# A change to a kernel

A Trainium2 kernel in raw Bass. Each change is traced through the code before it is run; then its result is given, and at the end why.

## The inputs

From the reference program:

~~~python
kernel_name = 'mk_decoder_postln_d1_seqx_r8_62f7e4'
~~~

The reference program's inputs, by name, type and shape:

~~~text
x: float32 [32, 128, 128]
ctx_1024: float32 [32, 128, 128]
mask_BxS2_ik1: int32 [32, 128]
L0_attn_ln1_g: float32 [128]
L0_attn_ln1_b: float32 [128]
L0_attn_ln2_g: float32 [128]
L0_attn_ln2_b: float32 [128]
L0_attn_ln3_g: float32 [128]
L0_attn_ln3_b: float32 [128]
L0_attn_w_pot: float32 [128, 2]
L0_attn_b_pot: float32 [2]
L0_attn_w_bk: float32 [2, 128]
L0_attn_b_bk: float32 [128]
L0_attn_w_qkv: float32 [128, 1536]
L0_attn_b_qkv: float32 [1536]
L0_attn_w_out: float32 [512, 128]
L0_attn_b_out: float32 [128]
L0_attn_w_ff1: float32 [128, 512]
L0_attn_b_ff1: float32 [512]
L0_attn_w_ff2: float32 [512, 128]
L0_attn_b_ff2: float32 [128]
L0_xattn_Wq: float32 [128, 128]
L0_xattn_bq: float32 [128]
L0_xattn_Wk: float32 [128, 128]
L0_xattn_bk: float32 [128]
L0_xattn_Wv: float32 [128, 128]
L0_xattn_bv: float32 [128]
L0_xattn_Wo: float32 [128, 128]
L0_xattn_bo: float32 [128]
L0_ffn_Wr: float32 [8, 128]
L0_ffn_W1: float32 [8, 512, 128]
L0_ffn_b1: float32 [8, 512]
L0_ffn_W2: float32 [8, 128, 512]
L0_ffn_b2: float32 [8, 128]
~~~

## The kernel

This version passes the check below. Parts that the changes do not touch are left out, as marked.

~~~python
from contextlib import ExitStack
import numpy as np
import concourse.bass as bass
from concourse import mybir
F32 = mybir.dt.float32
BF16 = mybir.dt.bfloat16
U32 = mybir.dt.uint32
F32R = mybir.dt.float32r
I32 = mybir.dt.int32
ALU = mybir.AluOpType
ACT = mybir.ActivationFunctionType
AX = mybir.AxisListType
P = 128
SEQS = 32
T = 4
G = SEQS // T
# ... lines 17 to 24 left out
TOPK = 2
TILES = SEQS * TOPK + EXP - 1
# ... lines 27 to 30 left out
PADS = EXP + TILES - SEQS * TOPK
REGION = (SEQS + TILES - SEQS * TOPK + 1) * P
# ... lines 33 to 54 left out
NB = 8
# ... lines 56 to 60 left out
BANK_FIRST.update((name, BANK[name]) for name in ("kf", "cv", "xh3T"))
# ... lines 62 to 68 left out
def bass_decoder(nc, A):
    ctx = ExitStack()
    with ctx:
        def sb(name, shape, dt=F32):
            return ctx.enter_context(nc.sbuf_tensor(name, shape, dt))
        def sem(name):
            return ctx.enter_context(nc.semaphore(name))
        bank = [ctx.enter_context(nc.psum_tensor(f"bank{n}", [P, 512], F32)) for n in range(NB)]
        x_all = sb("x_all", [P, SEQS + 2 * T, P])
        ident = sb("ident", [P, P])
        antid = sb("antid", [P, P])
        tri = sb("tri", [P, P])
        after = sb("after", [P, P])
# ... lines 82 to 124 left out
        xb_rows = [sb(f"xb_rows{k}", [P, T, RW]) for k in range(TOPK)]
        home_all = sb("home_all", [P, SEQS, TOPK], U32)
# ... lines 127 to 161 left out
        S = sb("S", [2 * SEQS, CN + 1, 4])
# ... lines 163 to 190 left out
        stats, mv, vare, rstd = (
            [sb(f"{name}_{n}", [P, T] + dims) for n in range(4)]
            for name, dims in (("stats", [6]), ("mv", [2]), ("vare", []), ("rstd", [])))
# ... lines 194 to 206 left out
        cT = [sb(f"cT{n}", [P, XC, P]) for n in range(2)]
        rsum = sb("rsum", [P, T, XH])
        cx = sb("cx", [P, T, XH, XD])
        cxT = sb("cxT", [P, GT])
        xb = xb_rows[0][:, :, 0:P]
        top8 = sb("top8", [P, T, 8])
        lg = sb("lg", [P, T, EXP])
        top_i = sb("top_i", [P, T, 8], U32)
        top_f = sb("top_f", [P, T, TOPK])
        onehot = sb("onehot", [P, T, TOPK, EXP], BF16)
        chosen = sb("chosen", [P, T, EXP], BF16)
        below = sb("below", [P, T])
        ratio = sb("ratio", [P, T])
        wsum, wrec = sb("wsum", [P, T]), sb("wrec", [P, T])
        places = sb("places", [P, T, EXP])
        picked = sb("picked", [P, T, TOPK, EXP])
        slot_f = sb("slot_f", [P, T, TOPK])
        slot_u = sb("slot_u", [P, T, TOPK], U32)
        rows_sb = v_sb[:, :, :].rearrange("p t n -> p (t n)")[:, 0:ROWS * RW].rearrange("p (r n) -> p r n", n=RW)
        xt = [rows_sb[:, n, 0:P] for n in range(ROWS)]
        tag = [rows_sb[:, n, P:RW] for n in range(ROWS)]
        xtT = [xnT[:, n * P:(n + 1) * P] for n in range(2)]
        w1c = [qT[:, :, :].rearrange("p a n -> p (a n)")[:, n * (FF + FC):(n + 1) * (FF + FC)]
               for n in range(2)]
        hx = [hT[:, :, n * P:(n + 1) * P] for n in range(2)]
        ysb = [xa[:, n, :] for n in range(UNROLL)]
        begun, begun_w = (kT[0:1, n, 0:(EXP - 1) * TILES].rearrange("p (e j) -> p e j", e=EXP - 1)
                          for n in range(2))
# ... lines 235 to 240 stand in the diff
            for name, dims in (("mvc", [2]), ("varec", []), ("rstdc", []), ("shiftc", [])))
        own = [xab[:, n, :] for n in range(UNROLL)]
        rest_ctx, ctx = ctx, ctx.enter_context(ExitStack())
        qr, kr = sb("qr", [P, XC, GT], F32R), sb("kr", [P, XC, GT], F32R)
        ctx.close()
        ctx = rest_ctx
        w2_t = sb("w2_t", [P, EXP, FC, P])
        full = [sem(f"bank{n}_full") for n in range(NB)]
        free = [sem(f"bank{n}_drained") for n in range(NB)]
        pre_loaded = sem("pre_loaded")
        pot_loaded = sem("pot_loaded")
        xT_loaded = [sem(f"xT_loaded{q}") for q in range(4)]
        ones_ready = sem("ones_ready")
        experts_loaded = sem("experts_loaded")
        x_loaded = [sem(f"x_loaded{q}") for q in range(4)]
        weights_loaded = sem("weights_loaded")
        ctx_loaded = sem("ctx_loaded")
        mask_loaded, maskb_ready = sem("mask_loaded"), sem("maskb_ready")
        pool_const = sem("pool_const")
        wpotg_ready, wpotc_ready = sem("wpotg_ready"), sem("wpotc_ready")
        wmean_mm, potbias_mm, potbias_ready = sem("wmean_mm"), sem("potbias_mm"), sem("potbias_ready")
        lnb_ready, cols_ready = sem("lnb_ready"), sem("cols_ready")
        bn1_ready, mv1_ready, vare1_ready, rstd1_ready = (
            sem("bn1_ready"), sem("mv1_ready"), sem("vare1_ready"), sem("rstd1_ready"))
        zpos_mm, zlink = sem("zpos_mm"), sem("zlink")
        z_ready, zln_ready, gamma_ready = sem("z_ready"), sem("zln_ready"), sem("gamma_ready")
        abs_done, exp_done = sem("abs_done"), sem("exp_done")
        drow_mm, scan_link, frac_ready, den_mm, green_ready = (
            sem("drow_mm"), sem("scan_link"), sem("frac_ready"), sem("den_mm"), sem("green_ready"))
        folded = sem("folded")
        bias_mm, bias_ready = sem("bias_mm"), sem("bias_ready")
        xbk_ready = sem("xbk_ready")
        x1_part = sem("x1_part")
        cumg_ready = sem("cumg_ready")
        sum_ready, bn_ready, mv_ready, vare_ready, rstd_ready, xn_ready = (
            [sem(f"{name}{n}") for n in range(4)]
            for name in ("sum_ready", "bn_ready", "mv_ready", "vare_ready", "rstd_ready", "xn_ready"))
        w2_loaded = sem("w2_loaded")
        rows_issued, rows_landed = sem("rows_issued"), sem("rows_landed")
        x1b_ready, xf_ready, xsum_ready, xab_ready = (
            sem("x1b_ready"), sem("xf_ready"), sem("xsum_ready"), sem("xab_ready"))
        high_ready = sem("high_ready")
        rsum_ready = sem("rsum_ready")
        below_ready, ratio_ready, route_link = sem("below_ready"), sem("ratio_ready"), sem("route_link")
        places_ready = sem("places_ready")
        chosen_ready, slot_ready = sem("chosen_ready"), sem("slot_ready")
        xb_copied = sem("xb_copied")
        scattered, xb_free = sem("scattered"), sem("xb_free")
        table_link, table_ready = sem("table_link"), sem("table_ready")
        padded, ends_ready = sem("padded"), sem("ends_ready")
        x_in = [sem(f"x_in{n}") for n in range(ROWS)]
        y_out = [sem(f"y_out{n}") for n in range(UNROLL)]
        turned, turned_copied = sem("turned"), sem("turned_copied")
        w1_in, h_mm, gelu_done, y_mm, y_added = (
            sem("w1_in"), sem("h_mm"), sem("gelu_done"), sem("y_mm"), sem("y_added"))
# ... lines 296 to 301 stand in the diff
            sem("rstdc_ready"), sem("outc_ready"))
        stored = [sem(f"stored{n}") for n in range(2)]
        dve_held, pool_held, sp_held = sem("dve_held"), sem("pool_held"), sem("sp_held")
        own_ready, y_drained = sem("own_ready"), sem("y_drained")
        LN3, LN2, LNA, LNB = range(4)
        xs = nc.dram_tensor("expert_in", (EXP * REGION + GT * TOPK, RW), F32, kind="Internal").ap()
        ys = nc.dram_tensor("expert_out", (SEQS * P * TOPK + PADS * P, P), F32, kind="Internal").ap()
        def nth(g, name):
            b = bank_of(g, name)
            if g is None:
                return NTH_FIRST[name]
            return g * PER_GROUP[b] + (FIRST[b] + (NTH_LAST if isinstance(g, int) else NTH)[name])
        def take(pe, g, name):
            b = bank_of(g, name)
            pe.wait_ge(free[b], nth(g, name) + 1)
            return bank[b]
        def filled(eng, g, name):
            b = bank_of(g, name)
            eng.wait_ge(full[b], nth(g, name) + 1)
            return bank[b]
        def drained(eng, g, name):
            eng.wait_ge(free[bank_of(g, name)], nth(g, name) + 2)
        def settled(eng, g, name):
            b = BANK[name]
            assert PER_GROUP[b] - NTH[name] == FIRST[b] - NTH_FIRST[name]
            eng.wait_ge(free[b], g * PER_GROUP[b] + (NTH_FIRST[name] + 2))
        def pad(eng, experts):
            for e in experts:
                n_pad = 1 if e < EXP - 1 else TILES - SEQS * TOPK + 1
# ... lines 331 to 336 stand in the diff
        POT_LOADS = [
            (w_pot[:, :], A["w_pot"]), (ln1_g[:, :], A["ln1_g"]), (ln1_b[:, :], A["ln1_b"]),
            (b_pot[:, :], A["b_pot"]),
        ]
        PRE_LOADS = [
            (ident[:, :], A["ident"]), (antid[:, :], A["antid"]), (fold_id[:, :], A["fold_id"]),
            (b_bk_bc[:, :], A["b_bk"].broadcast_to([P, P])), (tri[:, :], A["tri"]),
        ]
        LOADS = [
            (after[:, :], A["after"]), (future[:, :], A["future"]),
            (pos_only[:, :], A["pos_only"]),
            (ln2_g[:, :], A["ln2_g"]), (ln2_b[:, :], A["ln2_b"]),
            (ln3_g[:, :], A["ln3_g"]), (ln3_b[:, :], A["ln3_b"]),
            (w_bk_bc[:, 0, :], A["w_bk"][0:1, :].broadcast_to([P, P])),
            (w_bk_bc[:, 1, :], A["w_bk"][1:2, :].broadcast_to([P, P])),
            (w_qkv[:, :], A["w_qkv"]), (b_qk[:, :], A["b_qk"]), (b_v_row[:, :], A["b_v"]),
            (w_out[:, :, :], A["w_out"]), (b_out_bc[:, :], A["b_out"].broadcast_to([P, P])),
            (w_ff1[:, :], A["w_ff1"]), (b_ff1[:, :], A["b_ff1"]), (w_ff2[:, :, :], A["w_ff2"]),
            (b_ff2_bc[:, :], A["b_ff2"].broadcast_to([P, P])),
            (wq_t[:, :], A["wq_t"]), (wk_t[:, :], A["wk_t"]),
            (bq_col[:, :], A["bq"]), (bk_col[:, :], A["bk"]),
            (q_ones[:, :], A["q_ones"]), (k_ones[:, :], A["k_ones"]),
            (place[:, :, :], A["place"]),
            (wv_t[:, :], A["wv_t"]), (wo_t[:, :], A["wo_t"]), (bv_col[:, :], A["bv"]),
            (bo_row[:, :], A["bo"]), (wr_t[:, :], A["wr_t"]),
            (iota_e[:, :], A["iota_e"].broadcast_to([P, EXP])), (iota_t[:, :], A["iota_t"]),
            (home_all[:, :, :], A["home"]),
            (slot_u[:, :, :], A["no_slot"]),
# ... lines 365 to 371 left out
        def _(sp):
            for q in range(4):
                part = slice(q * 2 * GT, (q + 1) * 2 * GT)
                sp.dma_start(x_all[:, 8 * q:8 * q + 8, :],
                             A["x"][:, 8 * q:8 * q + 8, :]).then_inc(x_loaded[q], 16)
                sp.dma_start(xT_all[:, part], A["xT"][:, part]).then_inc(xT_loaded[q], 16)
            for dst, src in PRE_LOADS:
                sp.dma_start(dst, src).then_inc(pre_loaded, 16)
            for dst, src in LOADS:
                sp.dma_start(dst, src).then_inc(weights_loaded, 16)
            def load_mask(at):
                sp.dma_start(mask_i[0:P:32, :], A["mask"][:, bass.ds(at, GT)].broadcast_to([4, GT])
                             ).then_inc(mask_loaded, 16)
            sp.wait_ge(green_ready, 1)
            def load_context(at):
                sp.dma_start(ctxT[:, :], A["ctxT"][:, bass.ds(at, GT)]).then_inc(ctx_loaded, 16)
                load_mask(at)
            load_context(0)
            with sp.Fori(0, G - 1) as g:
                filled(sp, g, f"ks{XC - 1}")
                load_context(g * GT + GT)
                sp.wait_ge(scattered, g * (16 * T * TOPK) + 16 * T * TOPK)
                sp.sem_inc(xb_free, 1)
            sp.wait_ge(scattered, 16 * SEQS * TOPK)
            sp.sem_inc(xb_free, 1)
            filled(sp, G - 1, "st3i3")
            drained(sp, G - 1, "mT3")
            sp.dma_start(w2_t[:, :, :, :], A["w2_t"]).then_inc(w2_loaded, 16)
            def row_of(j):
                return sp.value_load(tab[0:1, 1, j:j + 1], min_val=0, max_val=EXP * REGION - P)
            def row_in(j, row):
                if j == 0:
                    sp.wait_ge(padded, 16 * EXP)
                    sp.wait_ge(scattered, 16 * (SEQS + T) * TOPK)
                    sp.sem_inc(rows_landed, 1)
                if j >= ROWS:
                    sp.wait_ge(y_out[j % UNROLL], 16 * ((j - ROWS) // UNROLL + 1))
                    sp.sem_inc(sp_held, 1)
                sp.dma_start(rows_sb[:, j % ROWS, :], xs[bass.ds(row, P), :]).then_inc(x_in[j % ROWS], 16)
            sp.wait_ge(ends_ready, 1)
            pad(sp, range(0, EXP, 2))
            sp.wait_ge(table_ready, 1)
            early = [row_of(j) for j in range(4)]
            for j in range(TILES):
                row_in(j, early[j] if j < 4 else row_of(j))
            for n in range(UNROLL):
                sp.wait_ge(y_out[n], 16 * len(range(n, TILES, UNROLL)))
            both = ys[0:SEQS * P * TOPK, :].rearrange("(p s k) n -> p s (k n)", p=P, k=TOPK)
            def rows_back(g, first, last):
                return sp.dma_start(two_rows[g][:, first:last, :, :].rearrange("p t k n -> p t (k n)"),
# ... lines 422 to 428 stand in the diff
                sp.sem_inc(sp_held, 1)
                if g + 1 == G:
                    sp.wait_ge(rest_out, 1)
                sp.dma_start(A["out"][:, g * T:g * T + T, :], acc[g][:, :, :]).then_inc(stored[g % 2], 16)
            for n in range(2):
                sp.wait_ge(stored[n], 16 * (G // 2))
        @block.scalar
        def _(act):
            for dst, src in POT_LOADS:
                act.dma_start(dst, src).then_inc(pot_loaded, 16)
            act.wait_ge(z_ready, 1)
            nc.scalar.activation(zabs[:, :], zpot[:, 1, :], ACT.Abs).then_inc(abs_done, 1)
            act.wait_ge(abs_done, 1)
            nc.scalar.activation(zln[:, :], zabs[:, :], ACT.Exp, scale=-1.0).then_inc(exp_done, 1)
            act.wait_ge(exp_done, 1)
            nc.scalar.activation(zabs[:, :], zln[:, :], ACT.Ln, bias=1.0).then_inc(zln_ready, 1)
            act.wait_ge(weights_loaded, 16 * len(LOADS))
            act.wait_ge(ones_ready, 2)
            nc.scalar.activation(lnb_cols[:, 1, :], ones[:, :], ACT.Copy, scale=ln2_b[:, 0:1]).then_inc(cols_ready, 1)
            nc.scalar.activation(lnb_cols[:, 2, :], ones[:, :], ACT.Copy, scale=bv_col[:, 0:1]).then_inc(cols_ready, 1)
            for dst, src in EXPERT_LOADS:
                act.dma_start(dst, src).then_inc(experts_loaded, 16)
            nc.scalar.activation(w_out[:, :, :], w_out[:, :, :], ACT.Copy, scale=ETA).then_inc(folded, 1)
            nc.scalar.activation(wq_t[:, :], wq_t[:, :], ACT.Copy, scale=XSCALE).then_inc(folded, 1)
            nc.scalar.activation(place_r[:, :, :], place[:, :, :], ACT.Copy).then_inc(folded, 1)
            nc.scalar.activation(ident_b[:, :], ident[:, :], ACT.Copy).then_inc(folded, 1)
            nc.scalar.activation(future_b[:, :], future[:, :], ACT.Copy).then_inc(folded, 1)
            nc.scalar.activation(pos_only_b[:, :], pos_only[:, :], ACT.Copy).then_inc(folded, 1)
            nc.scalar.activation(tri_b[:, :], tri[:, :], ACT.Copy).then_inc(folded, 1)
# ... lines 458 to 467 left out
            def queries(g, p):
                drain(g, f"q{p}", qT[:, p, :], ACT.Identity, bias=bg_qk[:, p:p + 1])
            def high_part(g, name, bias):
                b = filled(act, g, name)
                nc.scalar.activation(high[:, :], b[:, :], ACT.Identity, bias=bias).then_inc(high_ready, 1)
# ... lines 473 to 476 left out
            def keys(g, p):
                drain(g, f"k{p}", kT[:, p, :], ACT.Identity, bias=bg_qk[:, PAIRS + p:PAIRS + p + 1])
            def heb_copy(g, t):
                drain(g, f"hpv{t}", hebT[t % 2][:, :, :].rearrange("p a n -> p (a n)"))
            def placed_keys(g, c):
                b = filled(act, g, f"ks{c}")
                nc.scalar.activation(kr[:, c, :], b[:, :], ACT.Identity, bias=k_ones[:, c:c + 1]
                                     ).then_inc(free[bank_of(g, f"ks{c}")], 1)
            def placed_queries(g, c):
                b = filled(act, g, f"qs{c}")
                nc.scalar.activation(qr[:, c, :], b[:, :], ACT.Identity, bias=q_ones[:, c:c + 1]
# ... lines 488 to 548 left out
                act.wait_ge(xn_ready[LNB], ln_nth(g, T - 1) + 1)
                nc.scalar.activation(xb_rows[1][:, :, 0:P], xb[:, :, :], ACT.Copy).then_inc(xb_copied, 1)
                act.wait_ge(below_ready, g + 1)
                nc.scalar.activation(ratio[:, :], below[:, :], ACT.Exp).then_inc(ratio_ready, 1)
                if not last:
                    drain(g, "xh3T", xnT[:, :])
                    keys_high(g)
                    context_values(g)
            with act.Fori(0, G - 1) as g:
                group(g)
            group(G - 1, True)
            act.wait_ge(ends_ready, 1)
            pad(act, range(EXP - 1, 0, -2))
            act.sem_inc(gelu_done, 2)
            def gelu(j):
                act.wait_ge(h_mm, j + 1 + 2)
                act.wait_ge(y_mm, j + 1)
                for c in range(FC):
                    ins = nc.scalar.activation(hx[j % 2][:, c, :], bank[2 + j % 2][:, c * P:(c + 1) * P], ACT.Gelu,
                                               bias=w1c[j % 2][:, FF + c:FF + c + 1])
                ins.then_inc(gelu_done, 1)
            def own_rows(j):
                act.wait_ge(x_in[j % ROWS], 16 * (j // ROWS + 1))
                nc.scalar.activation(own[j % UNROLL], xt[j % ROWS], ACT.Copy,
                                     scale=tag[j % ROWS][:, OWN - P:OWN - P + 1]).then_inc(own_ready, 1)
            act.sem_inc(own_ready, UNROLL)
            for j in range(TILES):
                gelu(j)
                own_rows(j)
# ... lines 578 to 584 stand in the diff
                last_norm(g)
        @block.gpsimd
        def _(pool):
            nc.gpsimd.memset(ones[:, :], 1.0).then_inc(ones_ready, 1)
            nc.gpsimd.memset(mean_w[:, :], 1.0 / P).then_inc(ones_ready, 1)
            nc.gpsimd.memset(minus_half[:, :], -0.5).then_inc(pool_const, 1)
            nc.gpsimd.memset(Y[:, 0:2, :, :, :], 0.0).then_inc(pool_const, 1)
            nc.gpsimd.memset(S[:, 0, :], 0.0).then_inc(pool_const, 1)
            nc.gpsimd.memset(vpad[:, :, :, :], 0.0).then_inc(pool_const, 1)
            nc.gpsimd.memset(ones_b[:, :], 1.0).then_inc(pool_const, 1)
            for k in range(TOPK):
                nc.gpsimd.memset(xb_rows[k][:, :, :], 0.0).then_inc(pool_const, 1)
            for n in range(2):
                nc.gpsimd.memset(negmax[n][:, :, :], 0.0).then_inc(pool_const, 1)
            nc.gpsimd.memset(mask_i[:, :], 0).then_inc(pool_const, 1)
            pool.wait_ge(pool_const, 10)
            nc.gpsimd.memset(Y[:, 0, 0, 0, :], 1.0).then_inc(pool_const, 1)
            nc.gpsimd.memset(Y[:, 1, 1, 0, :], 1.0).then_inc(pool_const, 1)
            nc.gpsimd.memset(S[:, 0, 2:3], 1.0).then_inc(pool_const, 1)
            nc.gpsimd.memset(vpad[:, :, :, XD:XD + 1], 1.0).then_inc(pool_const, 1)
            nc.gpsimd.memset(xb_rows[0][:, :, OWN:OWN + 1], 1.0).then_inc(pool_const, 1)
            for q in range(4):
                part = slice(8 * q, 8 * q + 8)
                pool.wait_ge(mv1_ready, q + 1)
                nc.gpsimd.tensor_scalar(rstd1[:, part], mv1[:, part, 1], EPS, None, ALU.add).then_inc(vare1_ready, 1)
                pool.wait_ge(vare1_ready, q + 1)
                nc.gpsimd.tensor_tensor(rstd1[:, part], rstd1[:, part], minus_half[:, part], ALU.pow
                                        ).then_inc(rstd1_ready, 1)
            nc.gpsimd.memset(x_all[:, SEQS:, :], 0.0).then_inc(folded, 1)
            def ln_scale(stage, k, t, n=1):
                last = ln_nth(k, t + n)
                pool.wait_ge(mv_ready[stage], last)
                pool.sem_inc(pool_held, 1)
# ... lines 618 to 630 left out
            def masks(k):
                pool.wait_ge(mask_loaded, k * 16 + 16)
                pool.sem_inc(pool_held, 1)
                nc.gpsimd.tensor_copy(mask_b[:, :], mask_i[:, :]).then_inc(maskb_ready, 1)
            def heb_residual(k, first=False):
                pool.wait_ge(sum_ready[LN2], ln_nth(k, T))
                if not first:
                    pool.wait_ge(sum_ready[LN3], ln_nth(k, 0))
                pool.sem_inc(pool_held, 1)
# ... lines 640 to 646 left out
            def group_sum(k):
                pool.wait_ge(xf_ready, k + 1)
                pool.wait_ge(sum_ready[LN3], ln_nth(k, T))
                pool.sem_inc(pool_held, 1)
                nc.gpsimd.tensor_tensor(xsum[:, :, :], xf[:, :, :], xheb[:, :, :], ALU.add
                                        ).then_inc(xsum_ready, 1)
            def row_out(t):
                for k in range(TOPK):
# ... lines 655 to 657 left out
            def rows_out():
                for t in range(T):
                    row_out(t)
                    pool.sem_inc(rows_issued, 1)
# ... lines 662 to 681 left out
            def group(g, last=False):
# ... lines 683 to 717 left out
                pool.sem_inc(pool_held, 1)
            with pool.Fori(0, G - 1) as g:
                group(g)
            group(G - 1, True)
            rows_out()
            def results_out(j):
                pool.wait_ge(y_added, j + 1 + 2)
                pool.sem_inc(pool_held, 1)
# ... lines 726 to 730 left out
            def last_scale(g):
                pool.wait_ge(mvc_ready, g * T + T)
                pool.sem_inc(pool_held, 1)
# ... lines 734 to 738 left out
            for g in range(G):
                last_scale(g)
        @block.vector
        def _(dve):
            nc.vector.memset(gamma[:, SEQS:], 0.0).then_inc(scan_link, 1)
            nc.vector.memset(green[:, :, SEQS:], 0.0).then_inc(scan_link, 1)
            def first_stats(q):
                dve.wait_ge(x_loaded[q], 16)
                for n in range(8 * q, 8 * q + 8):
                    nc.vector.bn_stats(st1[:, n, :], x_all[:, n, :]).then_inc(bn1_ready, 1)
# ... lines 749 to 762 left out
            nc.vector.tensor_tensor(w_potc[:, :], w_potg[:, :], bank[2][:, 0:2], ALU.subtract
# ... lines 764 to 767 left out
            nc.vector.tensor_copy(pot_bias[:, :], bank[3][:, 0:2]).then_inc(potbias_ready, 1)
# ... lines 769 to 775 left out
            nc.vector.tensor_tensor(
                zpot[:, :, :], bank[4][:, 0:2 * SEQS].rearrange("p (s a) -> p a s", a=2),
# ... lines 778 to 803 left out
            link(nc.vector.tensor_copy(d_row[:, :, :].rearrange("p a n -> p (a n)"), bank[5][0:rows, 0:2 * P]))
# ... lines 805 to 864 left out
            nc.vector.tensor_scalar(neg_id[:, :], ident[0:SEQS, 0:SEQS], -1.0, None, ALU.mult
# ... lines 866 to 869 left out
            nc.vector.tensor_tensor(bg_qk[:, :], bank[7][:, 0:2 * PAIRS], b_qk[:, :], ALU.add
                                    ).then_inc(bias_ready, 1)
            dve.wait_ge(bias_mm, 2)
            nc.vector.tensor_copy(bg_v[:, :], bank[2][:, :]).then_inc(bias_ready, 1)
            dve.wait_ge(bias_mm, 3)
            nc.vector.tensor_tensor(bg_ff1[:, :], bank[3][:, 0:FC], b_ff1[:, :], ALU.add).then_inc(bias_ready, 1)
            dve.wait_ge(bias_mm, 4)
            nc.vector.tensor_copy(bo_bc[:, :], bank[4][:, 0:P]).then_inc(bias_ready, 1)
            dve.wait_ge(den_mm, 1)
            link(nc.vector.tensor_copy(den[:, :, :].rearrange("p a s -> p (a s)"), bank[6][:, 0:2 * SEQS]))
# ... lines 880 to 886 left out
            def ln_stats(stage, k, t, src):
                dve.wait_ge(sum_ready[stage], ln_nth(k, t) + 1)
                nc.vector.bn_stats(stats[stage][:, t, :], src).then_inc(bn_ready[stage], 1)
            def ln_moments(stage, k, t):
                dve.wait_ge(bn_ready[stage], ln_nth(k, t) + 1)
                dve.sem_inc(dve_held, 1)
                nc.vector.bn_aggr(mv[stage][:, t, :], stats[stage][:, t, :]).then_inc(mv_ready[stage], 1)
# ... lines 894 to 947 left out
            def heb_sum(g, k, t):
# ... lines 949 to 954 left out
                dve.sem_inc(sum_ready[LN3], 1)
# ... lines 956 to 978 left out
            def group(g, last=False):
# ... lines 980 to 982 left out
                def residual_stats(stage, name, t, src):
                    drained(dve, g, name)
                    dve.sem_inc(sum_ready[stage], 1)
# ... lines 986 to 1072 left out
                for k in range(TOPK):
# ... lines 1074 to 1086 left out
                dve.sem_inc(dve_held, 1)
# ... lines 1088 to 1091 left out
                dve.sem_inc(dve_held, 1)
# ... lines 1093 to 1100 left out
                nc.vector.tensor_copy(top_f[:, :, :], top_i[:, :, 0:TOPK]).then_inc(route_link, 1)
                dve.wait_ge(route_link, g * 6 + 3)
                nc.vector.tensor_tensor(
                    onehot[:, :, :, :].rearrange("p t k e -> p (t k) e"),
                    iota_e[:, :].unsqueeze(1).broadcast_to([P, T * TOPK, EXP]),
                    top_f[:, :, :].rearrange("p t k -> p (t k)").unsqueeze(2).broadcast_to(
                        [P, T * TOPK, EXP]), ALU.is_equal).then_inc(route_link, 1)
# ... lines 1108 to 1126 left out
                for k in range(TOPK):
                    ins = nc.vector.tensor_tensor(picked[:, :, k, :], onehot[:, :, k, :], places[:, :, :],
# ... lines 1129 to 1138 left out
            with dve.Fori(0, G - 1) as g:
                group(g)
            group(G - 1, True)
# ... lines 1142 to 1146 left out
            drained(dve, G - 1, "rank")
# ... lines 1148 to 1172 left out
            dve.sem_inc(turned_copied, 2)
            dve.sem_inc(y_added, 2)
            dve.sem_inc(y_drained, 2)
            def turned_rows(j):
                dve.wait_ge(turned, j + 1 + UNROLL)
                dve.wait_ge(h_mm, j + 1)
                nc.vector.tensor_copy(xtT[j % 2], bank[j % 2][:, 0:P]).then_inc(turned_copied, 1)
# ... lines 1180 to 1185 left out
            def results(j, e):
# ... lines 1187 to 1189 left out
                nc.vector.tensor_tensor(ysb[j % UNROLL], bank[4 + j % 2][:, 0:P],
                                        b2_bc[:, bass.ds(e, 1), :].rearrange("p a n -> p (a n)"), ALU.add
                                        ).then_inc(y_drained, 1)
            def weighed(j):
                dve.wait_ge(own_ready, j + 1 + UNROLL)
                dve.wait_ge(y_drained, j + 1 + 2)
                nc.vector.scalar_tensor_tensor(
                    out=ysb[j % UNROLL], in0=ysb[j % UNROLL], scalar=tag[j % ROWS][:, GATE - P:GATE - P + 1],
                    in1=own[j % UNROLL], op0=ALU.mult, op1=ALU.add).then_inc(y_added, 1)
            dve.wait_ge(table_ready, 1)
            dve.wait_ge(experts_loaded, 16 * len(EXPERT_LOADS))
            experts = [expert_of(0), expert_of(1), expert_of(2)]
            weights(0, experts[0])
            weights(1, experts[1])
            turned_rows(0)
            turned_rows(1)
            for j in range(TILES):
                if j + 2 < TILES:
                    turned_rows(j + 2)
                    weights(j + 2, experts[j + 2])
                if j > 0:
                    weighed(j - 1)
                if j + 3 < TILES:
                    experts.append(expert_of(j + 3))
                results(j, experts[j])
            weighed(TILES - 1)
            def combine(g):
                if g == 0:
                    dve.wait_ge(y_back_part, 16)
# ... lines 1219 to 1231 stand in the diff
                    nc.vector.bn_aggr(mvc[g][:, t, :], stats[0][:, t, :]).then_inc(mvc_ready, 1)
            def shift(g):
                dve.wait_ge(rstdc_ready, g + 1)
                nc.vector.scalar_tensor_tensor(out=shiftc[g][:, :], in0=mvc[g][:, :, 0], scalar=-1.0,
                                               in1=rstdc[g][:, :], op0=ALU.mult, op1=ALU.mult
                                               ).then_inc(shiftc_ready, 1)
            for g in range(G):
                combine(g)
                if g:
# ... lines 1241 to 1247 stand in the diff
        @block.tensor
        def _(pe):
            mm = nc.tensor.matmul
            def fill(n, b=7):
                for _ in range(n):
                    mm(bank[b][:, 0:P], mean_w[:, :], ones[:, :], start=True, stop=True)
            def potentials(q):
                fill(1)
                pe.wait_ge(xT_loaded[q], 16)
                for n in range(8 * q, 8 * q + 8):
                    ins = mm(bank[4][:, 2 * n:2 * n + 2], xT_all[:, n * P:(n + 1) * P], w_potc[:, :],
                             start=True, stop=True)
                ins.then_inc(zpos_mm, 1)
            pe.wait_ge(ones_ready, 2)
            fill(25)
            pe.wait_ge(pot_loaded, 16 * len(POT_LOADS))
            pe.wait_ge(ones_ready, 2)
            pe.wait_ge(wpotg_ready, 1)
            mm(bank[2][:, 0:2], mean_w[:, :], w_potg[:, :], start=True, stop=True).then_inc(wmean_mm, 1)
            pe.wait_ge(lnb_ready, 1)
            mm(bank[3][:, 0:2], lnb_cols[:, 0, :], w_pot[:, :], start=True, stop=False)
            mm(bank[3][:, 0:2], ones[0:1, :], b_pot[:, :], start=False, stop=True).then_inc(potbias_mm, 1)
            pe.wait_ge(wpotc_ready, 1)
            for q in range(4):
                potentials(q)
            pe.wait_ge(pre_loaded, 16 * len(PRE_LOADS))
            pe.wait_ge(zlink, 4)
            for part in range(2):
                for way, perm in enumerate((ident, antid)):
                    last = mm(bank[5][SEQS * way:SEQS * way + SEQS, P * part:P * part + P],
# ... lines 1278 to 1280 left out
            for j in range(2 * PAIRS):
                last = mm(bank[7][:, j:j + 1], w_qkv[:, j * P:(j + 1) * P], ln2_b[:, :], start=True, stop=True)
            last.then_inc(bias_mm, 1)
            pe.wait_ge(cols_ready, 2)
            mm(bank[2][:, :], lnb_cols[:, 1, :], w_qkv[:, 2 * FF:3 * FF], start=True, stop=False)
            mm(bank[2][:, :], ones[0:1, :], b_v_row[:, :], start=False, stop=True).then_inc(bias_mm, 1)
            for j in range(FC):
                last = mm(bank[3][:, j:j + 1], w_ff1[:, j * P:(j + 1) * P], ln3_b[:, :], start=True, stop=True)
            last.then_inc(bias_mm, 1)
            mm(bank[4][:, 0:P], lnb_cols[:, 2, :], wo_t[:, :], start=True, stop=False)
            mm(bank[4][:, 0:P], ones[0:1, :], bo_row[:, :], start=False, stop=True).then_inc(bias_mm, 1)
# ... lines 1292 to 1297 left out
            for part in range(2):
                o = bank[6][:, SEQS * part:SEQS * part + SEQS]
                mm(o, frac[0:2 * SEQS, part, :], fold_id[:, :], start=True, stop=False)
                last = mm(o, d_row[0:SEQS, part, :], neg_id[:, :], start=False, stop=True)
# ... lines 1302 to 1304 left out
            for b in range(NB):
                pe.sem_inc(free[b], 1)
            def done(g, ins, name):
# ... lines 1308 to 1310 left out
            def spin(b, n, first=0):
                for _ in range(n):
                    mm(b[:, tile(first).start:], ident_b[:, :],
                       future_b[:, :].unsqueeze(1).broadcast_to([P, T - first, P]), start=True, stop=True)
            def turn(g, name, stage, k, src, spins=(0, 0, 0, 0), b=None):
                b = b or take(pe, g, name)
                for t in range(T):
                    spin(b, spins[t], t)
                    pe.wait_ge(xn_ready[stage], ln_nth(k, t) + 1)
                    ins = nc.tensor.transpose(b[:, tile(t)], src[:, t, :], ident[:, :])
                done(g, ins, name)
            def wide(g, name, lhsT, rhs):
                b = take(pe, g, name)
                done(g, mm(b[:, :], lhsT, rhs, start=True, stop=True), name)
            def decays(g, k):
                pe.wait_ge(cumg_ready, k + 1)
                b = take(pe, g, "decay")
                mm(b[:, :], after[:, :], cumg[:, :, :].rearrange("p t n -> p (t n)"), start=True, stop=True)
                for t in range(T):
                    ins = mm(b[:, tile(t)], ident_b[:, :], future_b[:, :], start=False,
                             stop=True, skip_group_check=True)
                done(g, ins, "decay")
# ... lines 1333 to 1345 left out
            def scores(g, t):
# ... lines 1347 to 1349 left out
                for p in range(PAIRS):
                    for r in range(2):
                        rows = slice(HD * r, HD * r + HD)
                        ins = mm(halves[r][:, tile(p)], kT[rows, p, tile(t)], qT[rows, p, tile(t)],
                                 start=True, stop=True)
                        if p == PAIRS - 1:
                            done(g, ins, f"at{t}r{r}")
# ... lines 1357 to 1359 left out
            def context_values(g):
                b = take(pe, g, "cv")
                for t in range(T):
                    ins = mm(b[:, tile(t)], ctxT[:, tile(t)], wv_t[:, :], start=True, stop=True)
                done(g, ins, "cv")
            def place_keys(g):
# ... lines 1366 to 1368 left out
                for part, rows in enumerate((high, low)):
                    for c in range(XC):
                        r = slice(32 * c, 32 * c + 32)
                        mm(b[c][:, :], place_r[r, 2 + part, :], rows[r, :], start=(part == 0), stop=False)
                for c in range(XC):
                    r = slice(32 * c, 32 * c + 1)
                    done(g, mm(b[c][:, :], pos_only_b[r, :], mask_b[r, :], start=False, stop=True), f"ks{c}")
            def place_queries(g):
                drained(pe, g, "qf")
                b = [take(pe, g, f"qs{c}") for c in range(XC)]
                for part, rows in enumerate((high, low)):
                    for c in range(XC):
                        r = slice(32 * c, 32 * c + 32)
                        ins = mm(b[c][:, :], place_r[r, part, :], rows[r, :], start=(part == 0), stop=(part == 1))
                        if part == 1:
                            done(g, ins, f"qs{c}")
            def weigh(g, t):
# ... lines 1386 to 1389 left out
                for p in range(PAIRS):
                    for r in range(2):
                        h = 2 * p + r
                        ins = mm(b[HD * r:HD * r + HD, tile(p)], v_sb[:, t, h * HD:(h + 1) * HD],
                                 at[t % 2][:, r, p, :], start=True, stop=True)
                done(g, ins, f"hpv{t}")
            def heb_out(g, t):
                drained(pe, g, f"hpv{t}")
                b = take(pe, g, f"wo{t}")
                for p in range(PAIRS):
                    ins = mm(b[:, 0:P], hebT[t % 2][:, p, :], w_out[:, p, :], start=(p == 0),
                             stop=(p == PAIRS - 1))
                done(g, ins, f"wo{t}")
# ... lines 1403 to 1405 left out
            spin(b, 6)
            pe.wait_ge(sum_ready[LN2], 1)
            spin(b, 6)
            pe.wait_ge(sum_ready[LN2], T)
            spin(b, 6)
# ... lines 1411 to 1431 left out
            def group(g, last=False):
                def max_scores(t):
# ... lines 1434 to 1436 left out
                    for c in range(XC):
                        for i in range(4):
                            rows = slice(32 * i, 32 * i + 32)
                            ins = mm(b[i][:, tile(c)], qr[rows, c, tile(t)], kr[rows, c, tile(t)],
                                     start=True, stop=True)
                            if c == XC - 1:
                                done(g, ins, f"mx{t}i{i}")
                def turn_max(t):
# ... lines 1445 to 1447 left out
                    done(g, nc.tensor.transpose(b[:, 0:P], negmax[t % 2][:, :, :].rearrange("p i n -> p (i n)"),
                                             ident[:, :]), f"mT{t}")
                def key_scores(t):
                    b = [take(pe, g, f"st{t}i{i}") for i in range(4)]
                    drained(pe, g, f"mT{t}")
                    for c in range(XC):
                        for i in range(4):
                            rows = slice(32 * i, 32 * i + 32)
                            ins = mm(b[i][:, tile(c)], kr[rows, c, tile(t)], qm[t % 2][rows, c, :],
                                     start=True, stop=True)
                            if c == XC - 1:
                                done(g, ins, f"st{t}i{i}")
                def attend(t):
# ... lines 1461 to 1465 left out
                    for c in range(XC):
                        for i in range(4):
                            ins = mm(b[32 * i:32 * i + 32, tile(c)], vpad[:, t, 4 * c + i, :],
                                     pT[t % 2][:, i, c, :], start=True, stop=True)
                    done(g, ins, f"xpv{t}")
                def turn_context(t):
                    drained(pe, g, f"xpv{t}")
                    b = take(pe, g, f"ctT{t}")
                    for c in range(XC):
                        ins = nc.tensor.transpose(b[:, tile(c)], cT[t % 2][:, c, :], ident[:, :])
                    done(g, ins, f"ctT{t}")
# ... lines 1477 to 1482 left out
                for t in range(T):
                    b = take(pe, g, f"ff2t{t}")
                    for c in range(FC):
                        if t == 0:
                            drained(pe, g, f"ff1c{c}")
                        ins = mm(b[:, 0:P], hT[:, c, tile(t)], w_ff2[:, c, :], start=(c == 0),
                                 stop=(c == FC - 1))
                    done(g, ins, f"ff2t{t}")
# ... lines 1491 to 1547 left out
                for t in range(T):
                    drained(pe, g, f"ctT{t}")
                    ins = nc.tensor.transpose(b[:, tile(t)], cx[:, t, :, :].rearrange("p h d -> p (h d)"),
                                              ident[:, :])
                done(g, ins, "cxT")
# ... lines 1553 to 1555 left out
                for t in range(T):
                    b = take(pe, g, f"xo{t}")
                    done(g, mm(b[:, 0:P], cxT[:, tile(t)], wo_t[:, :], start=True, stop=True), f"xo{t}")
# ... lines 1559 to 1568 left out
                for t in range(T):
                    ins = mm(b[:, t * EXP:(t + 1) * EXP], xnT[:, tile(t)], wr_t[:, :], start=True, stop=True)
                done(g, ins, "rl")
# ... lines 1572 to 1577 left out
                mm(b[:, 0:T * EXP], tri_b[:, :], chosen[:, :, :].rearrange("p t e -> p (t e)"), start=True,
                   stop=True)
                for t in range(T - 1):
                    later = T - 1 - t
                    mm(b[:, (t + 1) * EXP:T * EXP], ones_b[:, :],
                       chosen[:, t, :].unsqueeze(1).broadcast_to([P, later, EXP]), start=False, stop=True,
                       skip_group_check=True)
                for t in range(T):
                    ins = mm(b[:, T * EXP:T * EXP + EXP], ones_b[:, :], chosen[:, t, :], start=(t == 0),
                             stop=(t == T - 1))
                done(g, ins, "rank")
            with pe.Fori(0, G - 1) as g:
                group(g)
            group(G - 1, True)
            for b in range(NB):
                pe.wait_ge(free[b], (G - 1) * PER_GROUP[b] + FIRST[b] + LAST[b] + 1)
            spin(bank[7], 6)
            for n in range(T):
                pe.wait_ge(rows_issued, n + 1)
                spin(bank[7], 11)
            pe.wait_ge(rows_landed, 1)
            spin(bank[7], 6)
# ... lines 1600 to 1602 left out
            pe.sem_inc(turned, UNROLL)
            pe.sem_inc(h_mm, 2)
            pe.sem_inc(y_mm, 2)
            def turn_rows(j):
                pe.wait_ge(x_in[j % ROWS], 16 * (j // ROWS + 1))
                nc.tensor.transpose(bank[j % 2][:, 0:P], xt[j % ROWS], ident[:, :]).then_inc(turned, 1)
            def hidden(j):
                pe.wait_ge(w1_in, j + 1)
                for c in range(FC):
                    ins = mm(bank[2 + j % 2][:, c * P:(c + 1) * P], w1c[j % 2][:, c * P:(c + 1) * P],
                             xtT[j % 2], start=True, stop=True)
                ins.then_inc(h_mm, 1)
            def outputs(j):
                e = pe.value_load(tab[0:1, 0, j:j + 1], min_val=0, max_val=EXP - 1)
                if j + 1 == TILES:
                    pe.wait_ge(y_drained, j + 1)
                pe.wait_ge(gelu_done, j + 1 + 2)
                for c in range(FC):
                    ins = mm(bank[4 + j % 2][:, 0:P], hx[j % 2][:, c, :],
                             w2_t[:, bass.ds(e, 1), c, :].rearrange("p a n -> p (a n)"), start=(c == 0),
                             stop=(c == FC - 1))
                ins.then_inc(y_mm, 1)
            turn_rows(0)
            turn_rows(1)
            pe.wait_ge(turned_copied, 2 + 1)
            hidden(0)
            pe.wait_ge(turned_copied, 2 + 2)
            for j in range(TILES):
                if j + 2 < TILES:
                    turn_rows(j + 2)
# ... lines 1633 to 1638 stand in the diff
    c = np.ascontiguousarray
    head, d = np.divmod(np.arange(32), XD)
    place = np.zeros((XC, 32, 4, 4, 32), np.float32)
    for which, copies in enumerate(((0, 1), (2,), (0, 2), (1,))):
        for n in copies:
            place[:, np.arange(32), which, head, n * XD + d] = 1.0
    row_one = np.zeros((4, 32, XC), np.float32)
    row_one[:, 24, :] = 1.0
    k_one = np.zeros((4, 32, XC), np.float32)
    for n in range(XC):
        k_one[:, 28 + n, n] = 1.0
    pos = np.zeros((P, 4, 32), np.float32)
    pos[:, :, 24] = MASKED
    b = f["L0_attn_b_qkv"]
    return {
        "x": c(f["x"].transpose(1, 0, 2)), "xT": c(f["x"].reshape(SEQS * P, P).T),
        "ctxT": c(f["ctx_1024"].reshape(SEQS * P, P).T), "mask": c(f["mask_BxS2_ik1"].reshape(1, -1)),
        "w_pot": f["L0_attn_w_pot"], "b_pot": f["L0_attn_b_pot"].reshape(1, 2),
        "ln1_g": f["L0_attn_ln1_g"].reshape(P, 1), "ln1_b": f["L0_attn_ln1_b"].reshape(P, 1),
        "ln2_g": f["L0_attn_ln2_g"].reshape(P, 1), "ln2_b": f["L0_attn_ln2_b"].reshape(P, 1),
        "ln3_g": f["L0_attn_ln3_g"].reshape(P, 1), "ln3_b": f["L0_attn_ln3_b"].reshape(P, 1),
        "ident": np.eye(P, dtype=np.float32), "antid": c(np.eye(P, dtype=np.float32)[::-1]),
        "tri": (i128[:, None] <= i128[None, :]).astype(np.float32),
        "after": (i128[:, None] > i128[None, :]).astype(np.float32),
        "future": (i128[None, :] < i128[:, None]).astype(np.float32) * np.float32(FAR),
        "pos_only": pos.reshape(P, P), "place": place.reshape(P, 4, P),
        "fold_id": c(np.tile(np.eye(SEQS, dtype=np.float32), (2, 1))),
        "w_bk": f["L0_attn_w_bk"], "b_bk": f["L0_attn_b_bk"].reshape(1, P),
# ... lines 1667 to 1684 left out
        "home": c(np.arange(SEQS * P * TOPK, dtype=np.uint32).reshape(P, SEQS, TOPK)),
        "no_slot": c(np.arange(P * T * TOPK, dtype=np.uint32).reshape(P, T, TOPK) + EXP * REGION),
        "spare": c(np.pad((np.arange(PADS * P, dtype=np.uint32) + SEQS * P * TOPK)[:, None],
# ... lines 1688 to 1702 left out
~~~

## The check

Each version is built for the chip and then run in the instruction-level simulator with its race detector on. The run must end, and the outputs must be finite and agree with the reference within bounds. A version can fail by a data race, a semaphore race, a deadlock, NaN or inf, wrong values, a read of memory that it has not written, or a refusal by the build. The simulator fills memory that was never written with NaN and refuses most reads of bytes that still belong to an earlier tile.

## Change 1, to the kernel above

~~~diff
--- before.py
+++ after.py
@@ -235,6 +235,7 @@
         two_rows = [mix[:, m // 2, m % 2 * 2 * GT:(m % 2 + 1) * 2 * GT].rearrange(
             "p (t k n) -> p t k n", t=T, k=TOPK) for m in range(4)] + [
             x_all[:, m * T * TOPK:(m + 1) * T * TOPK, :].rearrange("p (t k) n -> p t k n", k=TOPK) for m in range(4)]
+        SUMS = {2: 6, 4: 7, 6: 0, 7: 1}
         acc = [x1, x1b, xbk, cumg, x2, xheb, xn, decay]
         mvc, varec, rstdc, shiftc = (
             [sb(f"{name}{m}", [P, T] + dims) for m in range(G)]
@@ -296,6 +297,7 @@
         combined = sem("combined")
         y_back = [sem(f"y_back{n}") for n in range(G)]
         y_back_part = sem("y_back_part")
+        y_summed = sem("y_summed")
         shiftc_ready, rest_out = sem("shiftc_ready"), sem("rest_out")
         bnc_ready, mvc_ready, varc_ready, rstdc_ready, outc_ready = (
             sem("bnc_ready"), sem("mvc_ready"), sem("varc_ready"),
@@ -331,6 +333,8 @@
                 end = eng.value_load(ends_i[0:1, e:e + 1], min_val=e * REGION, max_val=e * REGION + SEQS * P)
                 rows = xs[bass.ds(end, n_pad * P), :]
                 eng.dma_start(rows.bitcast(U32), A["spare"][e * P:(e + n_pad) * P, :]).then_inc(padded, 16)
+        def summed(g, t):
+            return bank[SUMS[g]][:, t * P:(t + 1) * P] if g in SUMS else acc[g][:, t, :]
         def ln_nth(k, t):
             return k * T + t
         block = ctx.enter_context(nc.Block())
@@ -422,7 +426,10 @@
                                     both[:, g * T + first:g * T + last, :])
             rows_back(0, 0, 2).then_inc(y_back_part, 16)
             rows_back(0, 2, T).then_inc(y_back[0], 16)
+            AFTER = {2: y_back_part, 3: y_back[0], 4: y_back[1], 6: y_back[2], 7: y_back[3]}
             for g in range(1, G):
+                if g in AFTER:
+                    sp.wait_ge(AFTER[g], 16)
                 rows_back(g, 0, T).then_inc(y_back[g], 16)
             for g in range(G):
                 sp.wait_ge(outc_ready, g + 1)
@@ -578,7 +585,7 @@
             def last_norm(g):
                 act.wait_ge(shiftc_ready, g + 1)
                 for t in range(T if g + 1 < G else T // 2):
-                    ins = nc.scalar.activation(acc[g][:, t, :], acc[g][:, t, :], ACT.Identity,
+                    ins = nc.scalar.activation(acc[g][:, t, :], summed(g, t), ACT.Identity,
                                                scale=rstdc[g][:, t:t + 1], bias=shiftc[g][:, t:t + 1])
                 ins.then_inc(outc_ready, 1)
             for g in range(G):
@@ -1219,13 +1226,19 @@
                     nc.vector.tensor_tensor(acc[g][:, 0:2, :], two_rows[g][:, 0:2, 0, :], two_rows[g][:, 0:2, 1, :],
                                             ALU.add).then_inc(combined, 1)
                 first = 2 if g == 0 else 0
-                dve.wait_ge(y_back[g], 16)
-                nc.vector.tensor_tensor(acc[g][:, first:T, :], two_rows[g][:, first:T, 0, :],
-                                        two_rows[g][:, first:T, 1, :], ALU.add).then_inc(combined, 1)
+                if g in SUMS:
+                    dve.wait_ge(y_summed, list(SUMS).index(g) + 1)
+                    dve.sem_inc(dve_held, 1)
+                    dve.wait_ge(mvc_ready, g * T)
+                else:
+                    dve.wait_ge(y_back[g], 16)
+                    nc.vector.tensor_tensor(acc[g][:, first:T, :], two_rows[g][:, first:T, 0, :],
+                                            two_rows[g][:, first:T, 1, :], ALU.add).then_inc(combined, 1)
+                done = 2 + len([m for m in range(1, g + 1) if m not in SUMS])
                 for t in range(T):
-                    dve.wait_ge(combined, g + 2 if g or t >= 2 else 1)
+                    dve.wait_ge(combined, done if g or t >= 2 else 1)
                     dve.sem_inc(dve_held, 1)
-                    nc.vector.bn_stats(stats[0][:, t, :], acc[g][:, t, :]).then_inc(bnc_ready, 1)
+                    nc.vector.bn_stats(stats[0][:, t, :], summed(g, t)).then_inc(bnc_ready, 1)
                 for t in range(T):
                     dve.wait_ge(bnc_ready, g * T + t + 1)
                     dve.sem_inc(dve_held, 1)
@@ -1241,7 +1254,7 @@
                     shift(g - 1)
             shift(G - 1)
             for t in range(T // 2, T):
-                ins = nc.vector.tensor_scalar(acc[G - 1][:, t, :], acc[G - 1][:, t, :],
+                ins = nc.vector.tensor_scalar(acc[G - 1][:, t, :], summed(G - 1, t),
                                               mvc[G - 1][:, t, 0:1], rstdc[G - 1][:, t:t + 1],
                                               ALU.subtract, ALU.mult)
             ins.then_inc(rest_out, 1)
@@ -1633,6 +1646,18 @@
                 if j + 1 < TILES:
                     hidden(j + 1)
                 outputs(j)
+            def sum_rows(g):
+                pe.wait_ge(y_back[g], 16)
+                for k in range(TOPK):
+                    ins = mm(bank[SUMS[g]][:, :], ident[:, :], two_rows[g][:, :, k, :],
+                             start=(k == 0), stop=(k == TOPK - 1))
+                ins.then_inc(y_summed, 1)
+            pe.wait_ge(y_back_part, 16)
+            spin(bank[5], 5)
+            pe.wait_ge(y_back[1], 16)
+            spin(bank[5], 3)
+            for g in SUMS:
+                sum_rows(g)
 def host_layout(inp):
     f = {k: np.asarray(v) for k, v in inp.items()}
     i128 = np.arange(P)
~~~

### Trace

1. The hunks, in order.
- `SUMS = {2: 6, 4: 7, 6: 0, 7: 1}` maps groups to PSUM banks 6, 7, 0, 1.
- New semaphore `y_summed`.
- `summed(g, t)` gives columns `t*P:(t+1)*P` of `bank[SUMS[g]]`, else `acc[g][:, t, :]`.
- SP waits on `AFTER[g]` (16) before `rows_back(g, 0, T)` for g = 2, 3, 4, 6, 7.
- ACT `last_norm` reads `summed(g, t)` and writes `acc[g]`.
- DVE `combine` drops the add for g in SUMS, with its `y_back[g]` wait and `combined` increment. It adds waits on `y_summed` and `mvc_ready`, a count `done`, and `bn_stats` on `summed`.
- The DVE tail `tensor_scalar` reads `summed(7, t)`.
- PE gains `spin(bank[5], 5)`, `spin(bank[5], 3)` and `sum_rows(g)`, two matmuls per group into the whole bank.

2. Can the new SP waits block? G = 32 / 4 = 8. Group 2 waits on `y_back_part`, 3 on `y_back[0]`, 4 on `y_back[1]`, 6 on `y_back[2]`, 7 on `y_back[3]`. Each semaphore is raised once, by 16, by a DMA that SP issued earlier in its own stream. All five waits can be met, each by one increment only.

3. Are the new operands legal? `two_rows[g][:, :, k, :]` is [128, 4, 128], with k taking half of each 256-wide pair: 512 moving elements. The output is [128, 512] fp32, one bank, the limit that the Trainium skill, "PSUM — Partial Sum Buffer", states. `ident` is F32 and `x_all` (g = 4, 6, 7) is F32. The declaration of `mix` (g = 2) is left out. With lhsT = `ident`, k = 0 overwrites (`start=True`) and k = 1 adds, so column `t*P + n` holds row0 + row1, which is the slice `summed` reads. `bn_stats`, the activation and `tensor_scalar` each take one tensor input from PSUM; their scalars are in SBUF.

4. Are the reads of `two_rows` on PE ordered? `sum_rows(g)` begins with `pe.wait_ge(y_back[g], 16)`, the full count of the DMA that writes `two_rows[g]`. For g = 4, 6, 7 the slices are `x_all[:, 0:8]`, `[16:24]` and `[24:32]`, each written by its own DMA. This wait replaces the DVE wait that was removed.

5. Are banks 0, 1, 5, 6 and 7 free when PE writes them? Earlier readers: `turned_rows` (DVE) reads banks 0 and 1, `results` (DVE) reads `bank[4 + j % 2]`. The new PE writes come after `pe.wait_ge(y_back_part, 16)`. That DMA is issued after SP's `wait_ge(y_out[n], 16 * len(range(n, TILES, UNROLL)))`. `results_out(j)` waits `y_added >= j + 3`, which `weighed(j)` raises after `y_drained >= j + 3`, the completion of `results(j)`. The DMA that raises `y_out` is in lines 726 to 730, left out; SP's use of `y_out` as the end of the store of tile j places it behind that wait. For the transposed rows: `results(j)` follows `outputs(j)`, which waits on `gelu_done`, which waits on `h_mm`, which consumes `xtT` from `turned_rows(j)`. Banks 6 and 7 were released by `pe.wait_ge(free[b], ...)` after the groups, and only PE `spin(bank[7], ...)` touched bank 7 since. The tensor engine's matmuls complete in program order, by the same page. So the `y_back_part` wait covers all five banks.

6. The `y_summed` counts. PE raises it on the last matmul of g = 2, 4, 6, 7, to 1, 2, 3, 4. DVE waits `list(SUMS).index(g) + 1` = 1, 2, 3, 4. One producer, in order, and the counts match. PE waits only on DMAs from step 2, so no cycle through DVE arises.

7. The `combined` counts. g = 0 raises it to 1 and then 2; g = 1, 3, 5 raise it to 3, 4, 5. `done` = 2, 3, 3, 4, 4, 5, 5, 5 for g = 0 to 7. Every value has been produced by an earlier DVE instruction at the point of the wait.

8. Reuse of `stats[0]`. In the passing code the wait on `combined` followed an add issued after the `bn_aggr` reads of group g − 1. For g in SUMS the add is gone, so could `bn_stats` of group g overwrite `stats[0][:, t, :]` while those reads run? `dve.wait_ge(mvc_ready, g * T)` asks for 8, 16, 24, 28. `bn_aggr` raises `mvc_ready` once per t, so after group g − 1 it stands at 4g, the same numbers. This line closes the hazard. For g = 1, 3, 5 the add and its wait stand as before.

9. ACT reads of banks 6, 7, 0 in `last_norm(2)`, `(4)`, `(6)`. ACT waits `shiftc_ready >= g + 1`. `shift(g)` waits `rstdc_ready`, which Pool produces after `mvc_ready >= g * T + T`, after all four `bn_stats` of g, after `y_summed`. So the PE write and the DVE reads of that bank are finished. Later DVE work reads other banks: while ACT reads bank 0 for g = 6, DVE is in `combine(7)` on bank 1. PE meanwhile writes only banks of later groups. ACT writes all four tiles of `acc[g]` before raising `outc_ready`, so the store finds written bytes.

10. The last group. ACT `last_norm(7)` waits `shiftc_ready >= 8` and runs t in `range(T // 2)` = 0, 1, reading `bank[1][:, 0:128]` and `[:, 128:256]`. DVE issues `shift(7)`, which raises `shiftc_ready` to 8, and then at once runs t = 2, 3, reading `bank[1][:, 256:384]` and `[:, 384:512]`. Does any wait keep these apart? The DVE tail has no wait between `shift(G - 1)` and the `tensor_scalar` pair. ACT waits only on `shiftc_ready`; `rest_out` is awaited by SP alone, and DVE never waits on `outc_ready`. Both engines are released by the same event. Before the change both read SBUF halves of `acc[7]`, which are disjoint bytes. Now both read bank 1 over all 128 partitions, so every quadrant is shared. The Trainium skill, "PSUM — Partial Sum Buffer", states that two engines on one bank and quadrant collide even when both read, and even at disjoint columns, with ScalarE read against VectorE read measured. The two streams of reads are unordered accesses to one bank.

11. Remaining places. The writes of the last group go to `acc[7]` t = 0, 1 (ACT) and t = 2, 3 (DVE); SP waits `outc_ready >= 8` and `rest_out >= 1` before the store. No SBUF or PSUM is added, only one semaphore.

12. Weighing. The counts in steps 2, 6, 7 and 8 agree, and the bank reuse in steps 5 and 9 is ordered. The dtype of `mix` is unseen and gives no printed ground for a refusal. The fault that stands is step 10: ACT and DVE reading bank 1 with nothing between them, a missing order present on every schedule, near the end of the run. The forecast is a PSUM bank conflict reported as a data race; a pass follows only if the detector lets two reads of disjoint columns through.

Verdict before the run: it fails with a data race (chance of passing: 30 in 100).

### Result

The version failed with a data race.

~~~text
PsumBankConflict: PSUM bank conflict (core 0): Activation READ(bank1) and the earlier DVE READ(bank1) both use PSUM bank 1, partitions 0-31, and nothing orders them: the earlier instruction is DVE instruction #1697 and engine Activation is only synchronized with DVE instructions through #1695.
Prior Instruction I-6870 : DVE TensorScalarPtr out=[dt.float32@decay_set+384:[[512, 128], [1, 128]]] in=[dt.float32@bank1_set+384:[[512, 128], [1, 128]], dt.float32@mvc7_set+6:[[8, 128], [1, 1]], dt.float32@rstdc7_set+3:[[4, 128], [1, 1]]] op0=AluOpType.subtract reverse0=False op1=AluOpType.mult reverse1=False apply_transpose=False is_tensor_scalar_addr=False is_scalar_tensor_tensor=False is_tensor_tensor_scan=False negate_second_output=False  update:S[rest_out]++1
Current Instruction I-2349 : ACT Activation wait:S[shiftc_ready]>=8 out=[dt.float32@decay_set:[[512, 128], [1, 128]]] in=[dt.float32@bank1_set:[[512, 128], [1, 128]], dt.float32@shiftc7_set:[[4, 128], [1, 1]], dt.float32@rstdc7_set:[[4, 128], [1, 1]], 0] func=ActivationFunctionType.Identity 
~~~

## Trying a fix

Step 10 found this fault. The message's DVE #1697 is the tail's t = 3 read, `bank1_set+384`. The Activation read is `last_norm(7)` at t = 0, waiting only on `shiftc_ready` >= 8. The DVE tail must wait for the final `outc_ready`, keeping the PSUM sum.

~~~diff
--- before.py
+++ after.py
@@ -1254,4 +1254,5 @@
                     shift(g - 1)
             shift(G - 1)
+            dve.wait_ge(outc_ready, G)
             for t in range(T // 2, T):
                 ins = nc.vector.tensor_scalar(acc[G - 1][:, t, :], summed(G - 1, t),
~~~

`outc_ready` reaches 8 once, on the last activation of `last_norm(7)`, so both ACT reads of bank 1 precede both DVE tail reads. ACT needs only `shift(7)`, issued before the new wait, so no cycle forms, and no later increment exists. SP still waits for `rest_out`. Groups 2, 4 and 6 are read in banks other than the one DVE reads next. The remaining risk is a second fault that the conflict hid. Chance of passing: 88 in 100.

The patched version passed the check.

The run confirms that the wait on `outc_ready` closes the conflict and that no second fault shows in the simulator; the patched version was not run on a chip. The patch cures the fault and keeps all four PSUM sums. It gives up the overlap of the two halves of group 7. "The DVE tail must wait" is too strong: ACT waiting behind the DVE reads would also order the pair.

## Why change 1 failed

The Trainium skill, "PSUM — Partial Sum Buffer", gives the rule: two engines on one bank and quadrant must be ordered, even for reads of disjoint columns. Before the change the same unordered split read disjoint bytes of `acc[7]` in SBUF, which kept it safe.

On a chip (not run), that page states that such overlapping reads raise `PSUM_COLLISION` and mostly return wrong data.

The trace in hindsight. Step 10 decided it. One statement in step 9 is false: DVE is not in `combine(7)` while ACT reads bank 0 for g = 6. DVE issues `shift(6)`, which releases that read, after `combine(7)`, so DVE is by then at `shift(7)` or what follows it. The conclusion of the step, that DVE no longer reads bank 0, holds. In step 10, "released by the same event" is not exact: ACT is released by `shiftc_ready` >= 8, raised when `shift(7)` completes, while the DVE tail waits for nothing after the `rstdc_ready` wait inside `shift(7)`. The missing order that the step found stands. Step 3 rested on the left-out declaration of `mix`; the build accepted it. Step 5 rested on the left-out `y_out` store and step 9 on Pool's left-out `rstdc_ready` producer; the patched version passes with banks 6, 7, 0 and 1 behind the same waits. The doubt in step 12, whether the detector lets two reads of disjoint columns through, is settled: it reports them.

To carry over. When a change moves a buffer from SBUF into a PSUM bank, check every place where two of TensorE, ScalarE and VectorE touch that bank, above all where ScalarE and VectorE split the buffer by columns. Accesses of two engines to one bank and quadrant need an order between them, reads included, where disjoint SBUF bytes needed none.
